# A change to a kernel

A Trainium2 kernel in raw Bass. Each change is traced through the code before it is run; then its result is given, and at the end why.

## The inputs

The reference program's inputs, by name, type and shape:

~~~text
x: float32 [32, 64, 256]
ctx_512: float32 [32, 1601, 128]
L0_xattn_Wq: float32 [256, 256]
L0_xattn_bq: float32 [256]
L0_xattn_Wk: float32 [128, 256]
L0_xattn_bk: float32 [256]
L0_xattn_Wv: float32 [128, 256]
L0_xattn_bv: float32 [256]
L0_xattn_Wo: float32 [256, 256]
L0_xattn_bo: float32 [256]
L0_attn_w_qkv: float32 [256, 768]
L0_ffn_gate_w: float32 [8, 256]
L0_ffn_rms_w: float32 [256]
L0_ffn_W1: float32 [8, 704, 256]
L0_ffn_W2: float32 [8, 704, 256]
L0_ffn_W3: float32 [8, 256, 704]
L1_xattn_Wq: float32 [256, 256]
L1_xattn_Wkv: float32 [512, 128]
L1_xattn_Wo: float32 [256, 256]
L1_attn_W_in: float32 [1024, 256]
L1_attn_W_out: float32 [256, 512]
L1_attn_conv_w_fwd: float32 [512, 4]
L1_attn_conv_b_fwd: float32 [512]
L1_attn_Wx_fwd: float32 [96, 512]
L1_attn_Wdt_fwd: float32 [512, 64]
L1_attn_bdt_fwd: float32 [512]
L1_attn_A_log_fwd: float32 [512, 16]
L1_attn_D_fwd: float32 [512]
L1_attn_conv_w_rev: float32 [512, 4]
L1_attn_conv_b_rev: float32 [512]
L1_attn_Wx_rev: float32 [96, 512]
L1_attn_Wdt_rev: float32 [512, 64]
L1_attn_bdt_rev: float32 [512]
L1_attn_A_log_rev: float32 [512, 16]
L1_attn_D_rev: float32 [512]
L1_ffn_wi_w: float32 [1024, 256]
L1_ffn_wo_w: float32 [256, 1024]
L1_ffn_lora_As: float32 [8, 16, 256]
L1_ffn_lora_Bs: float32 [8, 1024, 16]
L1_ffn_top_k_indices: int32 [2]
L1_ffn_top_k_values: float32 [2]
~~~

## The kernel

This version passes the check below. Parts that the changes do not touch are left out, as marked.

~~~python
import concourse.bass as bass
from concourse import mybir
from concourse.alu_op_type import AluOpType as ALU
from contextlib import ExitStack
F32 = mybir.dt.float32
F32R = mybir.dt.float32r
U32 = mybir.dt.uint32
I32 = mybir.dt.int32
ACT = mybir.ActivationFunctionType
AX = mybir.AxisListType
ds = bass.ds
P = 128
B, LQ, D = 32, 64, 256
LKV, DC = 1601, 128
H, DH = 16, 16
TOK = B * LQ
NT = TOK // P
KD = D // P
NB = 512
NBLK = TOK // NB
TPB = NB // P
LN_EPS, RMS_EPS = 1e-5, 1e-6
KT = -(-LKV // P)
# ... lines 24 to 26 left out
FLT_MAX = 3.4028234663852886e38
# ... lines 28 to 39 left out
    def sb(name, shape, dt=F32):
        return ctx.enter_context(nc.sbuf_tensor(name, shape, dt))
    def ps(name, shape, dt=F32):
        return ctx.enter_context(nc.psum_tensor(name, shape, dt))
    def sem(name):
        s = ctx.enter_context(nc.semaphore(name))
        sem.taken.append(s)
        return s
    sem.taken = []
# ... lines 49 to 64 left out
        sb, ps, sem = alloc(nc, ctx)
# ... lines 66 to 155 left out
                        nc.scalar.activation(rows[:, ds(t, 1), :].rearrange("p a d -> p (a d)"), xn[:, j, :], ACT.Copy)
                    act.wait_ge(transposed, t + UT + 1)
                    if rms is not None:
                        for c in range(KD):
                            ins = nc.scalar.activation(xnT[:, c, ds(t * P, P)], xT[:, j, c * P:(c + 1) * P],
                                                       ACT.Copy, scale=rms[:, c:c + 1])
                    else:
                        ins = nc.scalar.activation(xnT[:, :, ds(t * P, P)],
                                                   xT[:, j, 0:KD * P].rearrange("p (c n) -> p c n", c=KD), ACT.Copy)
                    ins.then_inc(copied, 1)
        @block.tensor
        def _(pe):
            pe.sem_inc(transposed, UT)
            pe.sem_inc(copied, UT)
            with pe.Fori(0, NT // UT) as turn:
                for j in range(UT):
                    t = turn * UT + j
                    pe.wait_ge(xn_done, t + 1)
                    pe.wait_ge(copied, t + 1)
                    for c in range(KD):
                        ins = nc.tensor.transpose(xT[:, j, c * P:(c + 1) * P], xn[:, j, c * P:(c + 1) * P], ident[:, :])
                    ins.then_inc(transposed, 1)
def project_queries(nc, ctx, tag, x_sb, ident, qT, wq, bq, loads, splits):
    sb, ps, sem = alloc(nc, ctx)
    xnT = normed(nc, ctx, tag)
    wq_sb = sb(f"{tag}_wq", [P, KD, D])
    bq_sb = sb(f"{tag}_bq", [P, KD])
    w_in = sem(f"{tag}_q_w_in")
    def all_loads(sp):
        sp.dma_start(wq_sb[:, :, :], wq).then_inc(w_in, 16)
        sp.dma_start(bq_sb[:, :], bq).then_inc(w_in, 16)
        loads(sp)
    layer_norm(nc, f"ln_{tag}", x_sb, xnT, ident, loads=all_loads)
    q_ps = ps(f"{tag}_q_ps", [P, 2, NB])
    q_made = sem(f"{tag}_q_made")
    q_done = sem(f"{tag}_q_done")
    block = open_block(nc, ctx, sem)
    parts = [(c, blk) for c in range(KD) for blk in range(NBLK)]
    @block.gpsimd
    def _(pool):
        splits(pool)
    @block.tensor
    def _(pe):
        pe.wait_ge(w_in, 32)
        for n, (c, blk) in enumerate(parts):
            if n >= 2:
                pe.wait_ge(q_done, n - 1)
            for k in range(KD):
                ins = nc.tensor.matmul(q_ps[:, n % 2, :], wq_sb[:, k, c * P:(c + 1) * P],
                                       xnT[:, k, blk * NB:(blk + 1) * NB], start=k == 0, stop=k == KD - 1)
            ins.then_inc(q_made, 1)
    @block.vector
    def _(dve):
        dve.wait_ge(w_in, 32)
        for n, (c, blk) in enumerate(parts):
            dve.wait_ge(q_made, n + 1)
            nc.vector.tensor_scalar(qT[:, c, blk * NB:(blk + 1) * NB], q_ps[:, n % 2, :], bq_sb[:, c:c + 1],
                                    DH ** -0.5, ALU.add, ALU.mult).then_inc(q_done, 1)
def cross_attention(nc, tag, x_sb, ident, x_sel, pair_mask, ctxT, wq, wk, wv, wo, bq, bv, bo):
    NG = (KT + 1) // 2
    NMB = 4
    QUADS = 4
    GROUPS = 4
    STEPS = B * NG
    WIDE = LKV // NB
    NARROW = LKV - WIDE * NB
    assert H == QUADS * GROUPS and KD * 2 == GROUPS and KD * NARROW <= NB
    def tiles(g):
        return [i for i in (2 * g, 2 * g + 1) if i < KT]
    def keys(i):
        return KLAST if i == KT - 1 else P
    def cols(i):
        return slice(i * P, i * P + keys(i))
    SHARES = [[(c, w * NB, NB)] for c in range(KD) for w in range(WIDE)] + [[(c, WIDE * NB, NARROW) for c in range(KD)]]
    assert len(SHARES) == NG
    PROLOGUE = (([("C",)] if bo is not None else []) + [("K", 0, 0)]
                + [op for n in range(NG) for op in ([("K", 0, n + 1)] if n + 1 < NG else [])
                   + [("M", 0, n, j) for j in range(QUADS)]]
                + [("V", 0), ("V", 1), ("K", 1, 0), ("K", 1, 1), ("T", 0)])
    def key_share(u, g):
# ... lines 236 to 241 stand in the diff
        if key_share(u, g)[0] < B:
            ops.append(("K",) + key_share(u, g))
        if s + 2 < STEPS:
            ops.append(("V", s + 2))
        if g == NG - 1 and u + 1 < B:
            ops.append(("T", u + 1))
        if s > 0:
            ops.append(("P", s - 1))
        if g == 1 and u > 0:
            ops.append(("S", u - 1))
        if g == 3 and u % 2 == 0 and u > 0:
            ops.append(("W", u // 2 - 1))
        return ops
    ORDER = PROLOGUE + [op for s in range(STEPS) for op in step_ops(s)] + [("P", STEPS - 1), ("S", B - 1), ("W", B // 2 - 1)]
    AT = {op: n for n, op in enumerate(ORDER)}
    READS = {"act": 0, "dve": 0}
    READ = []
    for op in ORDER:
        reader = "act" if op[0] in "KV" else "dve"
        READS[reader] += 1
        READ.append((reader, READS[reader]))
    with ExitStack() as ctx:
        sb, ps, sem = alloc(nc, ctx)
        qT = sb(f"{tag}_qT", [P, KD, TOK])
        wk_sb = sb(f"{tag}_wk", [P, D])
        wv_sb = sb(f"{tag}_wv", [P, D])
        wo_sb = sb(f"{tag}_wo", [P, GROUPS, D])
        bv_sb = sb(f"{tag}_bv", [P, GROUPS])
        bo_sb = sb(f"{tag}_bo", [P, D])
        mask = sb(f"{tag}_mask", [P, 2])
        sel = sb(f"{tag}_sel", [P, P])
        raw = sb(f"{tag}_raw", [P, 2, LKV])
        raw_hi = sb(f"{tag}_raw_hi", [P, 2, LKV + LKV % 2], F32R)
        raw_lo = sb(f"{tag}_raw_lo", [P, 2, LKV + LKV % 2], F32R)
        wk_hi = sb(f"{tag}_wk_hi", [P, D], F32R)
        wk_lo = sb(f"{tag}_wk_lo", [P, D], F32R)
        wv_hi = sb(f"{tag}_wv_hi", [P, D], F32R)
        wv_lo = sb(f"{tag}_wv_lo", [P, D], F32R)
        w_in = sem(f"{tag}_w_in")
        w_hi_done = sem(f"{tag}_w_hi_done")
        w_lo_done = sem(f"{tag}_w_lo_done")
        raw_hi_done = sem(f"{tag}_raw_hi_done")
        raw_lo_done = sem(f"{tag}_raw_lo_done")
        ctx_in = [sem(f"{tag}_ctx_in{j}") for j in range(2)]
        NW = 7 if bo is not None else 5
        def loads(sp):
            sp.dma_start(wk_sb[:, :], wk).then_inc(w_in, 16)
            sp.dma_start(wv_sb[:, :], wv).then_inc(w_in, 16)
            sp.dma_start(wo_sb[:, :, :], wo).then_inc(w_in, 16)
            sp.dma_start(mask[:, :], pair_mask).then_inc(w_in, 16)
            sp.dma_start(sel[:, :], x_sel).then_inc(w_in, 16)
            if bo is not None:
                sp.dma_start(bv_sb[:, :], bv).then_inc(w_in, 16)
                sp.dma_start(bo_sb[:, :], bo.partition_broadcast(P)).then_inc(w_in, 16)
            for b in range(2):
                sp.dma_start(raw[:, b, :], ctxT[b, :, :]).then_inc(ctx_in[b], 16)
        SPLITS = [(w * NB, NB if w < WIDE - 1 else LKV - w * NB) for w in range(WIDE)]
        def split_context(pool, b, w):
            pool.wait_ge(ctx_in[b % 2], 16 * (b // 2 + 1))
            k0, kn = SPLITS[w]
            of = (slice(0, P), b % 2, slice(k0, k0 + kn))
            nc.gpsimd.tensor_copy(raw_hi[of], raw[of]).then_inc(raw_hi_done, 1)
            pool.wait_ge(raw_hi_done, b * WIDE + w + 1)
            nc.gpsimd.tensor_tensor(raw_lo[of], raw[of], raw_hi[of].bitcast(F32), ALU.subtract).then_inc(raw_lo_done, 1)
        def split_first(pool):
            for part in (raw_hi, raw_lo):
                nc.gpsimd.memset(part[:, :, LKV:].bitcast(F32), 0.0)
            pool.wait_ge(w_in, 16 * NW)
            for n, (full, high, low) in enumerate(((wk_sb, wk_hi, wk_lo), (wv_sb, wv_hi, wv_lo))):
                nc.gpsimd.tensor_copy(high[:, :], full[:, :]).then_inc(w_hi_done, 1)
                pool.wait_ge(w_hi_done, n + 1)
                nc.gpsimd.tensor_tensor(low[:, :], full[:, :], high[:, :].bitcast(F32), ALU.subtract).then_inc(w_lo_done, 1)
            for b in range(2):
                for w in range(WIDE):
                    split_context(pool, b, w)
        def split_of(b, key):
            return b * WIDE + min(key // NB, WIDE - 1) + 1
        with ExitStack() as inner:
            project_queries(nc, inner, tag, x_sb, ident, qT, wq, bq, loads, split_first)
        qz = sb(f"{tag}_qz", [P, 2, KD, 2, LQ])
        qz_hi = sb(f"{tag}_qz_hi", [P, 2, KD, 2, LQ], F32R)
        kT_hi = sb(f"{tag}_kT_hi", [P, 3, NB], F32R)
        kT = sb(f"{tag}_kT", [P, 2, KD, LKV])
        v_sb = sb(f"{tag}_v", [P, NG, 2, H, 2 * DH])
# ... lines 326 to 332 stand in the diff
        sums = sb(f"{tag}_sums", [P, GROUPS * LQ])
        recip = sb(f"{tag}_recip", [P, GROUPS * LQ])
        bias = sb(f"{tag}_bias", [P, D])
        score_ps = ps(f"{tag}_score_ps", [P, QUADS, NB])
        misc_ps = ps(f"{tag}_misc_ps", [P, NMB, NB])
        filled = sem(f"{tag}_filled")
        const_done = sem(f"{tag}_const_done")
        qz_done = sem(f"{tag}_qz_done")
        qz_hi_done = sem(f"{tag}_qz_hi_done")
        kT_hi_done = sem(f"{tag}_kT_hi_done")
        misc_ready = sem(f"{tag}_misc_ready")
# ... lines 344 to 349 stand in the diff
        o_done = sem(f"{tag}_o_done")
        bias_done = sem(f"{tag}_bias_done")
        block = open_block(nc, ctx, sem)
        def bank(op):
            return misc_ps[:, AT[op] % NMB, :]
        def last_maximum(b, n):
            return max((("M", b, n, j) for j in range(QUADS)), key=lambda op: AT[op])
        def made(e, op):
            e.wait_ge(misc_ready, AT[op] + 1)
        def read_out(e, op):
            reader, n = READ[AT[op]]
            e.wait_ge(act_free if reader == "act" else dve_free, n)
        @block.sync
        def _(sp):
            for b in range(2, B):
                sp.wait_ge(raw_lo_done, (b - 1) * WIDE)
                sp.dma_start(raw[:, b % 2, :], ctxT[b, :, :]).then_inc(ctx_in[b % 2], 16)
            for b in range(2):
                sp.wait_ge(ctx_in[b], 16 * (B // 2))
        @block.tensor
        def _(pe):
            def open_bank(op):
                if AT[op] >= NMB:
                    read_out(pe, ORDER[AT[op] - NMB])
                return bank(op)
            def bias_row(op):
                dst = open_bank(op)
                for r in range(GROUPS):
                    ins = nc.tensor.matmul(dst[:, 0:D], bv_sb[:, r:r + 1].broadcast_to([P, P]), wo_sb[:, r, :],
                                           start=r == 0, stop=r == GROUPS - 1)
                ins.then_inc(misc_ready, 1)
            def project_keys(op):
                _, b, n = op
                dst = open_bank(op)
                pe.wait_ge(raw_lo_done, split_of(b, SHARES[n][0][1]))
                for m, (c, k0, kn) in enumerate(SHARES[n]):
                    kn += kn % 2
                    for i, (w, part) in enumerate(((wk_hi, raw_hi), (wk_lo, raw_hi), (wk_hi, raw_lo))):
                        ins = nc.tensor.matmul(dst[:, m * kn:(m + 1) * kn], w[:, c * P:(c + 1) * P],
                                               part[:, b % 2, k0:k0 + kn], start=i == 0, stop=i == 2)
                ins.then_inc(misc_ready, 1)
            def largest(op):
                _, b, n, j = op
                dst = open_bank(op)
                pe.wait_ge(kT_hi_done, b * NG + n + 1)
# ... lines 395 to 402 stand in the diff
            def turn_maxes(op):
                dst = open_bank(op)
                pe.wait_ge(max_done, op[1] + 1)
                for c in range(KD):
                    ins = nc.tensor.transpose(dst[:, c * P:(c + 1) * P],
                                              neg_max[:, c, :, :].rearrange("p j n -> p (j n)"), ident[:, :])
                ins.then_inc(misc_ready, 1)
            def project_values(op):
                b, g = divmod(op[1], NG)
                dst = open_bank(op)
                pe.wait_ge(raw_lo_done, split_of(b, tiles(g)[-1] * P))
                for h, i in enumerate(tiles(g)):
                    for m, (part, w) in enumerate(((raw_hi, wv_hi), (raw_hi, wv_lo), (raw_lo, wv_hi))):
                        ins = nc.tensor.matmul(dst[0:keys(i), h * D:(h + 1) * D], part[:, b % 2, cols(i)], w[:, :],
                                               start=m == 0, stop=m == 2)
                ins.then_inc(misc_ready, 1)
            def spread_sums(op):
                b = op[1]
                dst = open_bank(op)
                read_out(pe, ("P", b * NG + NG - 1))
                nc.tensor.matmul(dst[:, 0:GROUPS * LQ], sel[:, :], u_sb[:, b % 2, :, :].rearrange("p r q -> p (r q)"),
                                 start=True, stop=True).then_inc(misc_ready, 1)
            def project_out(op):
                dst = open_bank(op)
                pe.wait_ge(o_done, 2 * op[1] + 2)
                for r in range(GROUPS):
                    ins = nc.tensor.matmul(dst[:, 0:D], oT[:, r, :, :].rearrange("p b q -> p (b q)"), wo_sb[:, r, :],
                                           start=r == 0, stop=r == GROUPS - 1)
                ins.then_inc(misc_ready, 1)
            def weigh(op):
                s = op[1]
                g = s % NG
                dst = open_bank(op)
                pe.wait_ge(exp_done, 2 * s + 2)
                read_out(pe, ("V", s))
                mine = tiles(g)
                for h, i in enumerate(mine):
                    for r in range(GROUPS):
                        c, half = r // 2, r % 2
                        at = ((h * KD + c) * 2 + half) * LQ
                        for j in range(QUADS):
                            ins = nc.tensor.matmul(
                                dst[j * 32:(j + 1) * 32, r * LQ:(r + 1) * LQ],
                                v_sb[0:keys(i), g, h, 8 * c + 2 * j + half, :], probs[0:keys(i), s % 2, j, at:at + LQ],
                                start=h == 0 and r == 0, stop=h == len(mine) - 1 and r == GROUPS - 1, skip_group_check=True)
                ins.then_inc(misc_ready, 1)
            def scores(s):
                u, g = divmod(s, NG)
# ... lines 451 to 463 stand in the diff
                        rows = slice(j * 32, (j + 1) * 32)
                        nc.tensor.matmul(score_ps[0:kn, j, n * P:(n + 1) * P], kT[rows, u % 2, c, cols(mine[h])],
                                         qz[rows, u % 2, c, :, :].rearrange("p s q -> p (s q)"),
                                         start=n == 0, stop=False, skip_group_check=True)
                def lower(strips):
                    for j in strips:
                        nc.tensor.matmul(
                            score_ps[0:kn, j, 0:len(mine) * 2 * P], ones[j * 32:j * 32 + 1, 0:kn],
                            shift[j * 32:j * 32 + 1, u % 2, :].rearrange("p (a n) -> p a n", a=1
                                                                         ).broadcast_to([1, len(mine), 2 * P]),
# ... lines 474 to 482 stand in the diff
                    score(n, TRAIL)
                    if n + 2 < len(parts):
                        score(n + 2, LEAD)
                    elif n + 2 == len(parts):
                        lower(LEAD)
                if not last:
                    for j in LEAD:
                        largest(("M", u + 1, g, j))
                lower(TRAIL)
            pe.wait_ge(w_in, 16 * NW)
            pe.wait_ge(const_done, 1)
            pe.wait_ge(filled, 1)
            if bo is not None:
                bias_row(("C",))
            project_keys(("K", 0, 0))
            for n in range(NG):
                if n + 1 < NG:
                    project_keys(("K", 0, n + 1))
                for j in range(QUADS):
                    largest(("M", 0, n, j))
            project_values(("V", 0))
            project_values(("V", 1))
            project_keys(("K", 1, 0))
            project_keys(("K", 1, 1))
            turn_maxes(("T", 0))
            for s in range(STEPS):
                u, g = divmod(s, NG)
                scores(s)
                if key_share(u, g)[0] < B:
                    project_keys(("K",) + key_share(u, g))
                if s + 2 < STEPS:
                    project_values(("V", s + 2))
                if g == NG - 1 and u + 1 < B:
                    turn_maxes(("T", u + 1))
                if s > 0:
                    weigh(("P", s - 1))
                if g == 1 and u > 0:
                    spread_sums(("S", u - 1))
                if g == 3 and u % 2 == 0 and u > 0:
                    project_out(("W", u // 2 - 1))
            weigh(("P", STEPS - 1))
            spread_sums(("S", B - 1))
            project_out(("W", B // 2 - 1))
        @block.scalar
        def _(act):
            def keep_keys(op):
                _, b, n = op
                made(act, op)
                c, k0, kn = SHARES[n][0]
                m = len(SHARES[n])
                even = kn + kn % 2
                nc.scalar.activation(kT[:, b % 2, c:c + m, k0:k0 + kn],
                                     bank(op)[:, 0:m * even].rearrange("p (c k) -> p c k", c=m)[:, :, 0:kn], ACT.Copy
                                     ).then_inc(act_free, 1)
            def keep_values(op):
                g = op[1] % NG
                rows, n = slice(0, keys(tiles(g)[0])), len(tiles(g))
                made(act, op)
                nc.scalar.activation(
                    v_sb[rows, g, 0:n, :, 0:DH].rearrange("p a h d -> p (a h) d"),
                    bank(op)[rows, 0:n * D].rearrange("p (a d) -> p a d", d=DH), ACT.Copy).then_inc(act_free, 1)
            act.wait_ge(filled, 1)
            for n in range(NG):
                keep_keys(("K", 0, n))
            keep_values(("V", 0))
            keep_values(("V", 1))
            keep_keys(("K", 1, 0))
            keep_keys(("K", 1, 1))
            for s in range(STEPS):
                u, g = divmod(s, NG)
                rows, n = slice(0, keys(tiles(g)[0])), len(tiles(g)) * 2 * P
                if s > 1:
                    made(act, ("P", s - 2))
                for ph in range(2):
                    js = slice(2 * ph, 2 * ph + 2)
                    act.wait_ge(score_ready[ph], 2 * s + 2)
                    nc.scalar.activation(probs[rows, s % 2, js, 0:n], score_ps[rows, js, 0:n], ACT.Exp).then_inc(exp_done, 1)
                if key_share(u, g)[0] < B:
                    keep_keys(("K",) + key_share(u, g))
                if s + 2 < STEPS:
                    keep_values(("V", s + 2))
        @block.gpsimd
        def _(pool):
            def queries(b, to, done):
                nc.gpsimd.tensor_tensor(
                    to[:, b % 2, :, :, :].rearrange("p c s q -> p c s q"),
                    qT[:, :, b * LQ:(b + 1) * LQ].rearrange("p c (s q) -> p c s q", s=1).broadcast_to([P, KD, 2, LQ]),
                    mask[:, :].rearrange("p (c s q) -> p c s q", c=1, q=1).broadcast_to([P, KD, 2, LQ]), ALU.mult
                ).then_inc(done, 1)
            def round_keys(b, n):
                at = b * NG + n
                if at > 2:
                    made(pool, last_maximum(*divmod(at - 3, NG)))
                read_out(pool, ("K", b, n))
                c, k0, kn = SHARES[n][0]
                m = len(SHARES[n])
                even = kn + kn % 2
                nc.gpsimd.tensor_copy(kT_hi[:, at % 3, 0:m * even].rearrange("p (c k) -> p c k", c=m)[:, :, 0:kn],
                                      kT[:, b % 2, c:c + m, k0:k0 + kn]).then_inc(kT_hi_done, 1)
            pool.wait_ge(w_in, 16 * NW)
            for b in range(2):
                queries(b, qz_hi, qz_hi_done)
            nc.gpsimd.memset(v_sb[:, :, :, :, :], 1.0).then_inc(filled, 1)
            for n in range(NG):
                round_keys(0, n)
            for b in range(2):
                queries(b, qz, qz_done)
            round_keys(1, 0)
            round_keys(1, 1)
            for s in range(STEPS):
# ... lines 593 to 619 stand in the diff
                nc.vector.tensor_reduce(neg_max[:, :, :, 0], maxes[:, :, :, :], AX.X, ALU.max, negate=True
                                        ).then_inc(max_done, 1)
                made(dve, op)
                nc.vector.tensor_copy(shift[:, b % 2, :], bank(op)[:, 0:2 * P]).then_inc(dve_free, 1)
            def keep_sums(op):
                made(dve, op)
                nc.vector.tensor_copy(sums[:, :], bank(op)[:, 0:GROUPS * LQ]).then_inc(dve_free, 1)
            def divide(op):
                b = op[1]
                read_out(dve, op)
                nc.vector.reciprocal(recip[:, :], sums[:, :]).then_inc(recip_done, 1)
                dve.wait_ge(recip_done, b + 1)
                nc.vector.tensor_tensor(oT[:, :, b % 2, :], u_sb[:, b % 2, :, :],
                                        recip[:, :].rearrange("p (r q) -> p r q", q=LQ), ALU.mult).then_inc(o_done, 1)
            def add_out(op):
                made(dve, op)
                nc.vector.tensor_tensor(x_sb[:, op[1], :], bank(op)[:, 0:D], x_sb[:, op[1], :], ALU.add).then_inc(dve_free, 1)
            def gather(op):
                b, g = divmod(op[1], NG)
                total = u_sb[:, b % 2, :, :].rearrange("p r q -> p (r q)")
                made(dve, op)
                if g == 0:
                    nc.vector.tensor_copy(total, bank(op)[:, 0:GROUPS * LQ]).then_inc(dve_free, 1)
                else:
                    read_out(dve, ("P", op[1] - 1))
# ... lines 645 to 650 stand in the diff
                made(dve, ("C",))
                nc.vector.tensor_tensor(bias[:, :], bank(("C",))[:, 0:D], bo_sb[:, :], ALU.add).then_inc(dve_free, 1)
                read_out(dve, ("C",))
                nc.vector.tensor_tensor(x_sb, x_sb, bias[:, :].rearrange("p (a d) -> p a d", a=1).broadcast_to([P, NT, D]),
                                        ALU.add).then_inc(bias_done, 1)
                dve.wait_ge(bias_done, 1)
            for n in range(NG):
                for j in range(QUADS):
                    keep_max(("M", 0, n, j))
            keep_shift(("T", 0))
            for s in range(STEPS):
                u, g = divmod(s, NG)
                if u + 1 < B:
                    for j in TRAIL + LEAD:
                        keep_max(("M", u + 1, g, j))
                if g == 2 and u > 0:
                    divide(("S", u - 1))
                if g == NG - 1 and u + 1 < B:
                    keep_shift(("T", u + 1))
                if s > 0:
                    gather(("P", s - 1))
                if g == 1 and u > 0:
                    keep_sums(("S", u - 1))
                if g == 3 and u % 2 == 0 and u > 0:
                    add_out(("W", u // 2 - 1))
            gather(("P", STEPS - 1))
            keep_sums(("S", B - 1))
            divide(("S", B - 1))
            add_out(("W", B // 2 - 1))
def self_attention(nc, x_sb, ident, a):
    with ExitStack() as ctx:
        sb, ps, sem = alloc(nc, ctx)
        xnT = normed(nc, ctx, "s")
        w_sb = sb("s_w", [P, KD, 3 * D])
        mask = sb("s_mask", [P, 8])
        w_in = sem("s_w_in")
        def loads(sp):
            sp.dma_start(w_sb[:, :, :], a["s_w"]).then_inc(w_in, 16)
            sp.dma_start(mask[:, :], a["s_mask"]).then_inc(w_in, 16)
        layer_norm(nc, "ln_s", x_sb, xnT, ident, loads=loads)
        xt = sb("s_xt", [P, 2, KD, P])
        qz = sb("s_qz", [P, 2, 2, 8, LQ])
        kT = sb("s_kT", [P, 2, KD, P])
        v_sb = sb("s_v", [P, 2, D + P - 2 * DH])
        neg_max = sb("s_neg_max", [P, PAIRS])
        shifted = sb("s_shifted", [P, PAIRS, LQ])
        probs = sb("s_probs", [P, 2, PAIRS, P])
        pT = sb("s_pT", [P, PAIRS, P])
        total = sb("s_total", [P, 2, PAIRS])
        recip = sb("s_recip", [P, PAIRS])
        o_sb = sb("s_o", [P, H, DH])
        proj_ps = ps("s_proj_ps", [P, 2, NB])
        score_ps = ps("s_score_ps", [P, PAIRS, P])
        pT_ps = ps("s_pT_ps", [P, PAIRS, P])
        pv_ps = ps("s_pv_ps", [P, 2, 4 * P])
        zeroed = sem("s_zeroed")
        xt_done = sem("s_xt_done")
        proj_done = sem("s_proj_done")
        kv_done = sem("s_kv_done")
        q_done = sem("s_q_done")
        score_done = sem("s_score_done")
        max_done = sem("s_max_done")
        shift_done = sem("s_shift_done")
        probs_done = sem("s_probs_done")
        sum_done = sem("s_sum_done")
        trans_done = sem("s_trans_done")
        pT_done = sem("s_pT_done")
        pv_done = sem("s_pv_done")
        recip_done = sem("s_recip_done")
        o_done = sem("s_o_done")
        x_done = sem("s_x_done")
        block = open_block(nc, ctx, sem)
        @block.gpsimd
        def _(pool):
            nc.gpsimd.memset(v_sb[:, :, D:], 0.0)
            nc.gpsimd.memset(probs[:, :, :, :], 0.0).then_inc(zeroed, 1)
            def stage(tile, j, n):
                if n is not None:
                    pool.wait_ge(proj_done, n + 1)
                nc.gpsimd.tensor_copy(xt[:, j, :, :], xnT[:, :, tile]).then_inc(xt_done, 1)
# ... lines 731 to 815 left out
        def _(dve):
# ... lines 817 to 824 left out
            def shift(s, n):
                dve.wait_ge(score_done, n)
                own = score_ps[:, :, s * LQ:(s + 1) * LQ]
                nc.vector.tensor_reduce(neg_max[:, :], own, AX.X, ALU.max).then_inc(max_done, 1)
# ... lines 829 to 833 left out
            def sums(s, n):
                dve.wait_ge(probs_done, n)
                nc.vector.tensor_reduce(total[:, s, :], probs[:, s, :, s * LQ:(s + 1) * LQ], AX.X, ALU.add
# ... lines 837 to 870 left out
def experts(nc, x_sb, ident, a):
    with ExitStack() as ctx:
        sb, ps, sem = alloc(nc, ctx)
# ... lines 874 to 878 left out
        slot = sb("m_slot", [P, 2, NT], U32)
# ... lines 880 to 888 left out
        with ExitStack() as inner:
            route(nc, inner, x_sb, ident, a, w1, w2, w3, rms_w, prob, slot, block_expert, slot_rows,
# ... lines 891 to 894 left out
        sb, ps, inner_sem = alloc(nc, ctx)
# ... lines 896 to 901 left out
        def _(pool):
            for j in range(2):
                pool.wait_ge(stored[j], 16 * ((SLOT_BLOCKS + 1 - j) // 2))
            for t in range(NT):
                for i in range(2):
                    nc.gpsimd.indirect_dma_start(back[:, t, i, :], None, slot_out,
                                                 bass.IndirectOffsetOnAxis(ap=slot[:, i, t:t + 1], axis=0)
# ... lines 909 to 923 left out
def route(nc, ctx, x_sb, ident, a, w1, w2, w3, rms_w, prob, slot, block_expert, slot_rows,
          rms_in, w_in, zeroed, zero_out, scattered):
    sb, ps, sem = alloc(nc, ctx)
# ... lines 927 to 966 left out
    both = sb("m_both", [P, NE, NT])
    upto = sb("m_upto", [P, NE, NT])
    before = sb("m_before", [P, NE, NT])
# ... lines 970 to 1009 left out
    def _(dve):
# ... lines 1011 to 1020 left out
        def best(values, i, hot):
            link(nc.vector.tensor_reduce(top[:, i, :], values[:, :, :], AX.X, ALU.max))
            link(nc.vector.tensor_tensor(cand[:, :, :], values[:, :, :], over_experts(top[:, i, :]), ALU.is_equal))
            link(nc.vector.tensor_tensor(cand[:, :, :], cand[:, :, :], experts_all, ALU.mult))
            link(nc.vector.tensor_reduce(best_at[:, i, :], cand[:, :, :], AX.X, ALU.min))
# ... lines 1026 to 1047 left out
        link(nc.vector.tensor_reduce(blocks[:, :], over[:, :, :], AX.X, ALU.add))
# ... lines 1049 to 1053 left out
        for i, hot in enumerate((first, second)):
            link(nc.vector.tensor_tensor(mine[:, i, :, :], place[:, :, :], hot[:, :, :].rearrange("p t e -> p e t"),
                                         ALU.mult))
            link(nc.vector.tensor_reduce(slot_f[:, i, :], mine[:, i, :, :].rearrange("p e t -> p t e"), AX.X, ALU.add))
        nc.vector.tensor_copy(slot[:, :, :], slot_f[:, :, :]).then_inc(slot_done, 1)
# ... lines 1059 to 1061 left out
        link(nc.vector.tensor_reduce(expert_f[:, :], ended[:, :, :], AX.X, ALU.add))
# ... lines 1063 to 1065 left out
    def _(pool):
        pool.wait_ge(zero_out, 16)
        pool.wait_ge(slot_done, 1)
        for t in range(NT):
            for i in range(2):
                nc.gpsimd.indirect_dma_start(slot_rows, bass.IndirectOffsetOnAxis(ap=slot[:, i, t:t + 1], axis=0),
# ... lines 1072 to 1074 left out
    sb, ps, sem = alloc(nc, ctx)
# ... lines 1076 to 1224 left out
        sb, _, outer_sem = alloc(nc, ctx)
# ... lines 1226 to 1240 left out
def project(nc, x_sb, ident, a, zs, xc, xdbl, wx, wdt, wout, vecs, a_log, bc_rows, c_rows, dir_in):
# ... lines 1242 to 1244 left out
    with ExitStack() as ctx:
        sb, ps, sem = alloc(nc, ctx)
# ... lines 1247 to 1252 left out
        def loads(sp):
            sp.dma_start(win[:, :, :], a["b_win"]).then_inc(w_in, 16)
            sp.dma_start(wout[:, :, :], a["b_wout"]).then_inc(dir_in, 16)
            for d, tag in enumerate("fr"):
# ... lines 1257 to 1278 left out
        def _(sp):
            with sp.Fori(0, NBLK) as blk:
                for d in range(2):
# ... lines 1282 to 1284 left out
                    for i, part in enumerate((hi, lo)):
# ... lines 1286 to 1289 left out
        def _(pe):
# ... lines 1291 to 1302 left out
            def input_block(blk, first=False):
                for c in range(CI):
                    for i, (dst, moved, done) in enumerate(((x_ps, x_moved, x_done), (z_ps, z_moved, z_done))):
# ... lines 1306 to 1384 left out
def recur(nc, ctx, outer_sem, x_sb, ident, zs, xc, xdbl, wdt, wout, vecs, a_log, bc_rows, c_rows):
    sb, ps, sem = alloc(nc, ctx)
# ... lines 1387 to 1437 left out
    def _(sp):
        for k, (p, n) in enumerate(STATES):
# ... lines 1440 to 1624 left out
def feed_forward(nc, x_sb, ident, a):
    TOPK = 2
    with ExitStack() as ctx:
        sb, ps, sem = alloc(nc, ctx)
# ... lines 1629 to 1688 left out
        def _(pe):
# ... lines 1690 to 1692 left out
            for n, (k, c, cols) in enumerate(LORA):
# ... lines 1694 to 1698 left out
            with pe.Fori(0, NBLK) as blk:
                for c in range(CF):
                    for k, dst in enumerate((first_ps, second_ps)):
# ... lines 1702 to 1704 left out
                        for i in range(KD):
                            for m, (w, xs) in enumerate(((wk_hi, x_hi), (wk_hi, x_lo), (wk_lo, x_hi))):
# ... lines 1707 to 1712 left out
                for c in range(CF):
                    pe.wait_ge(h_lo_done, blk * CF + c + 3)
                    for i in range(TPB):
                        rows = slice(i * P, (i + 1) * P)
                        for m, (hs, w) in enumerate(((h_hi, wo_hi), (h_hi, wo_lo), (h_lo, wo_hi))):
# ... lines 1718 to 1721 left out
        def _(act):
# ... lines 1723 to 1725 left out
            for n, (k, c, cols) in enumerate(LORA):
# ... lines 1727 to 1745 left out
        def _(dve):
# ... lines 1747 to 1757 left out
            for n, (k, c, cols) in enumerate(LORA):
# ... lines 1759 to 1793 left out
        sb, ps, sem = alloc(nc, ctx)
# ... lines 1795 to 1880 left out
def kernel(**inputs):
# ... lines 1882 to 1890 left out
    return r.results[0]["out_x"].reshape(B, LQ, D)
~~~

## The check

Each version is built for the chip and then run in the instruction-level simulator with its race detector on. The run must end, and the outputs must be finite and agree with the reference within bounds. A version can fail by a data race, a semaphore race, a deadlock, NaN or inf, wrong values, a read of memory that it has not written, or a refusal by the build. The simulator fills memory that was never written with NaN and refuses most reads of bytes that still belong to an earlier tile.

## Change 1, to the kernel above

~~~diff
--- before.py
+++ after.py
@@ -236,6 +236,11 @@
         return (u + 1 + (g + 2) // NG, (g + 2) % NG)
     LEAD = (0, 1)
     TRAIL = (2, 3)
+    def pieces(n, j):
+        if j == TRAIL[0] and n < NG - 1:
+            c, k0, kn = SHARES[n][0]
+            return [(c, k0, kn // 2), (c, k0 + kn // 2, kn // 2)]
+        return SHARES[n]
     def step_ops(s):
         u, g = divmod(s, NG)
         ops = [("M", u + 1, g, j) for j in TRAIL + LEAD] if u + 1 < B else []
@@ -326,7 +331,7 @@
         probs = sb(f"{tag}_probs", [P, 2, QUADS, NB])
         ones = sb(f"{tag}_ones", [P, P], F32R)
         shift = sb(f"{tag}_shift", [P, 2, NB // 2], F32R)
-        maxes = sb(f"{tag}_maxes", [P, KD, QUADS, WIDE + 1])
+        maxes = sb(f"{tag}_maxes", [P, KD, QUADS, 2 * WIDE + 1])
         neg_max = sb(f"{tag}_neg_max", [P, KD, QUADS, P // QUADS])
         u_sb = sb(f"{tag}_u", [P, 2, GROUPS, LQ])
         oT = sb(f"{tag}_oT", [P, GROUPS, 2, LQ])
@@ -344,6 +349,7 @@
         act_free = sem(f"{tag}_act_free")
         dve_free = sem(f"{tag}_dve_free")
         max_done = sem(f"{tag}_max_done")
+        piece_ready = sem(f"{tag}_piece_ready")
         score_ready = [sem(f"{tag}_score_ready{ph}") for ph in range(2)]
         exp_done = sem(f"{tag}_exp_done")
         recip_done = sem(f"{tag}_recip_done")
@@ -395,8 +401,10 @@
                 if n == 0:
                     pe.wait_ge(qz_hi_done, b + 1)
                 rows = slice(j * 32, (j + 1) * 32)
-                for m, (c, k0, kn) in enumerate(SHARES[n]):
+                for m, (c, k0, kn) in enumerate(pieces(n, j)):
                     kn += kn % 2
+                    if m > 0:
+                        ins.then_inc(piece_ready, 1)
                     ins = nc.tensor.matmul(dst[:, m * kn:(m + 1) * kn], qz_hi[rows, b % 2, c, :, :].rearrange("p s q -> p (s q)"),
                                            kT_hi[rows, (b * NG + n) % 3, m * kn:(m + 1) * kn], start=True, stop=True)
                 ins.then_inc(misc_ready, 1)
@@ -451,13 +459,16 @@
                 mine = tiles(g)
                 kn = keys(mine[0])
                 parts = [(h, c) for h in range(len(mine)) for c in range(KD)]
+                last = u + 1 == B
+                if not last:
+                    for j in TRAIL:
+                        largest(("M", u + 1, g, j))
                 if g == 0:
                     pe.wait_ge(qz_done, u + 1)
                 if s > 0:
                     pe.wait_ge(exp_done, 2 * s - 1)
                 if g == 0:
                     read_out(pe, ("T", u))
-                last = u + 1 == B
                 def score(n, strips):
                     h, c = parts[n]
                     for j in strips:
@@ -474,9 +485,6 @@
                             start=False, stop=True, skip_group_check=True).then_inc(score_ready[j // 2], 1)
                 for n in range(2):
                     score(n, LEAD)
-                if not last:
-                    for j in TRAIL:
-                        largest(("M", u + 1, g, j))
                 if s > 0:
                     pe.wait_ge(exp_done, 2 * s)
                 for n in range(len(parts)):
@@ -593,27 +601,36 @@
                 u, g = divmod(s, NG)
                 if key_share(u, g)[0] < B:
                     round_keys(*key_share(u, g))
-                if g == 2 and 1 < u + 1 < B:
+                if g == 1 and 1 < u + 1 < B:
                     pool.wait_ge(exp_done, 2 * u * NG)
                     queries(u + 1, qz, qz_done)
-                if g == 3 and u + 2 < B:
+                if g == 2 and u + 2 < B:
                     made(pool, last_maximum(u, NG - 1))
                     queries(u + 2, qz_hi, qz_hi_done)
-                w = g - (NG - WIDE)
-                if w >= 0 and u + 2 < B:
+                w = g - (NG - 1 - WIDE)
+                if 0 <= w < WIDE and u + 2 < B:
                     made(pool, ("V", u * NG + (2 * w + 1 if w < WIDE - 1 else NG - 1)))
                     split_context(pool, u + 2, w)
         @block.vector
         def _(dve):
             def keep_max(op):
                 _, b, n, j = op
-                made(dve, op)
-                c, k0, kn = SHARES[n][0]
-                m = len(SHARES[n])
-                even = kn + kn % 2
-                nc.vector.tensor_reduce(maxes[:, c:c + m, j, k0 // NB],
-                                        bank(op)[:, 0:m * even].rearrange("p (c k) -> p c k", c=m)[:, :, 0:kn],
-                                        AX.X, ALU.max).then_inc(dve_free, 1)
+                parts = pieces(n, j)
+                c, k0, kn = parts[0]
+                m = len(parts)
+                slot = 2 * (k0 // NB)
+                if kn == NB // 2:
+                    dve.wait_ge(piece_ready, b * NG + n + 1)
+                    nc.vector.tensor_reduce(maxes[:, c:c + 1, j, slot], bank(op)[:, 0:kn], AX.X, ALU.max)
+                    made(dve, op)
+                    nc.vector.tensor_reduce(maxes[:, c:c + 1, j, slot + 1], bank(op)[:, kn:2 * kn], AX.X, ALU.max
+                                            ).then_inc(dve_free, 1)
+                else:
+                    made(dve, op)
+                    even = kn + kn % 2
+                    nc.vector.tensor_reduce(maxes[:, c:c + m, j, slot],
+                                            bank(op)[:, 0:m * even].rearrange("p (c k) -> p c k", c=m)[:, :, 0:kn],
+                                            AX.X, ALU.max).then_inc(dve_free, 1)
             def keep_shift(op):
                 b = op[1]
                 read_out(dve, ORDER[max(n for n in range(AT[op]) if ORDER[n][0] == "M")])
@@ -645,6 +662,7 @@
                     nc.vector.tensor_tensor(total, bank(op)[:, 0:GROUPS * LQ], total, ALU.add).then_inc(dve_free, 1)
             nc.vector.memset(ones[:, :].bitcast(F32), 1.0)
             nc.vector.memset(neg_max[:, :, :, :], 0.0)
+            nc.vector.memset(maxes[:, :, :, :], -3.0e38)
             nc.vector.memset(oT[:, :, :, :], 0.0).then_inc(const_done, 1)
             dve.wait_ge(const_done, 1)
             if bo is not None:
~~~

### Trace

**1. The hunks, in order.**
- `pieces(n, j)`: for j = 2 and n < NG−1, it splits the share into two halves of `kn // 2` keys. Otherwise it returns `SHARES[n]`.
- `maxes` gets a last dimension of `2 * WIDE + 1` instead of `WIDE + 1`.
- A new semaphore `piece_ready` is added.
- `largest` loops over `pieces(n, j)`. For `m > 0` the previous matmul gets `then_inc(piece_ready, 1)`. It writes `misc_ps` banks.
- `scores`: the TRAIL calls of `largest` move to the top, ahead of the waits on `qz_done`, `exp_done` and `("T", u)`. `last` moves up with them.
- The old TRAIL calls after `score(n, LEAD)` are removed.
- Pool loop: `qz` is written at g = 1, `qz_hi` at g = 2, and `split_context` runs at w = g − 3.
- `keep_max`: a split branch has two reduces, the first behind `piece_ready`, the second behind `made`. The slot becomes `2 * (k0 // NB)`.
- A new memset fills `maxes` with −3.0e38.

**2. Constants.** KT = ceil(1601/128) = 13, NG = 7, WIDE = 3, NARROW = 65, NB = 512, NMB = 4, STEPS = 224. `SHARES[0..5]` each hold one (c, k0, 512). `SHARES[6]` holds two entries, (0, 1536, 65) and (1, 1536, 65). Each `misc_ps[:, k, :]` is 512 fp32, which is 2 KiB, one whole bank.

**3. Who increments `piece_ready`.** The test in `largest` is `if m > 0`, with no condition on j or n.
- For n = 0..5 and j = 2, `pieces` has two entries, giving one increment.
- For n = 0..5 and j = 0, 1, 3, there is one entry and no increment.
- For n = 6, `pieces` returns `SHARES[6]` for every j. That has two entries, giving one increment for each of the four j.

The total per batch is 6 + 4 = 10.

**4. Who waits on it.** The wait is `dve.wait_ge(piece_ready, b * NG + n + 1)`, which assumes 7 per batch.

| op | wait value | count when its first half is done |
|---|---|---|
| (M,0,0,2) | 1 | 1 |
| (M,0,5,2) | 6 | 6 |
| (M,1,0,2) | 8 | 11 |
| (M,1,5,2) | 13 | 16 |
| (M,31,5,2) | 223 | 316 |

The counts agree for b = 0 only. After the prologue's four ops (M,0,6,j) the semaphore stands at 10. The wait for 8 is met by the increment of (M,0,6,1), an op in a different batch. The gap grows by 3 per batch, so from b = 1 on the wait guards nothing. No wait asks for more than arrives, so no hang comes from here.

**5. Batch 0, the prologue: does the correct count make the read safe?** For op (M,0,0,2), PE issues matmul m = 0 into `dst[:, 0:256]` with the increment attached. It then issues matmul m = 1 into `dst[:, 256:512]` with no wait between them.

DVE passes `piece_ready >= 1` and runs `tensor_reduce(..., bank(op)[:, 0:kn], ...)` on columns 0..255. `made(dve, op)` comes only after that reduce.

The stationary operand `qz_hi[rows, ...]` rearranged has 2·64 = 128 columns, so the second matmul writes all 128 partitions. The reduce reads all 128 partitions of the same bank.

The Trainium skill, "PSUM — Partial Sum Buffer", states that a TensorE write and a VectorE read on the same bank and quadrant collide even on disjoint columns, and that the guard must be by bank, not by address. Nothing orders the first reduce against matmul m = 1, in either direction. This is an unordered pair on one bank. It arises at the first split op of the prologue, at position `AT[("M",0,0,2)]`, on every schedule.

**6. Batch 1: the same bytes.** At s = 0, DVE has just finished `keep_shift(("T", 0))` and enters `keep_max(("M", 1, 0, 2))`. The wait for 8 passes at once (step 4).

What DVE knows of PE is `made(dve, ("T", 0))`, which covers ops up to T0 only. (M,1,0,2) is the next op in ORDER, and its matmul also waits on `kT_hi_done >= 8`. So the read of `bank(op)[:, 0:256]` is unordered with the very matmul that writes those columns. It can see the bank's content from four ops earlier, `("V", 1)`, or collide with ACT's copy of it. This is a plain race on the same addresses.

**7. Is `piece_ready` itself a semaphore race?** Only PE increments it. The Trainium skill, "TensorE: Matmul & The Clock Gate", states that matmuls start and end in program order, so each value is reached by one fixed increment. The wait is met too early but not ambiguously, and the fault shows as memory access.

**8. `maxes` slots and initial values.** Wide shares use slots 0, 2, 4, and for j = 2 also 1, 3, 5. The narrow share has 1536 // 512 = 3, so it uses slot 6, inside a size of 7. For j ≠ 2, slots 1, 3, 5 are written only by the memset, and −3.0e38 is finite and neutral under max.

The memset carries no increment. The following `oT` memset increments `const_done`, and `dve.wait_ge(const_done, 1)` follows. The first reduce of a split also carries no increment, but the second one does, and `keep_shift` waits on the last M through `read_out`. The narrow branch has kn = 65, not 256, so it takes the `else` path with m = 2. `kT_hi[rows, ..., m*256:(m+1)*256]` covers the two halves of the 512 rounded keys, so shapes match.

**9. Moving TRAIL in `scores`.** The order of `misc_ready` increments stays TRAIL, LEAD, K, V, which matches ORDER. `largest` carries its own waits (`open_bank`, `kT_hi_done`, `qz_hi_done`), so the removed block takes none away. `open_bank` waits on the reader of the op four back, issued in the previous step, whose read needs nothing later from PE. `kT_hi_done` for (u+1, g) comes from Pool two steps earlier. No cycle forms.

**10. Pool's earlier schedule.**
- `qz` slot (u+1)%2 was last read by the scores of batch u−1. `exp_done >= 2*u*NG` covers all of them, and the value is unchanged.
- `qz_hi` slot u%2 was last read by the M ops of batch u. `made(pool, last_maximum(u, NG-1))` closes it.
- `split_context` now runs at g = 3, 4, 5 and waits on V at u·7+1, +3, +6. PE issues those at steps g = −1, 1, 4, all before Pool needs them.
- Keys 0..511 are tiles 0..3 (V groups 0, 1), and keys 512..1023 are groups 2, 3, so the waits cover the readers of `raw_hi`.
- K reads of batch u ended at step (u−1, 4), earlier on PE.
- `ctx_in` for u+2 needs `raw_lo_done >= (u+1)*3`, which is reached after batch u's splits.

These are all closed.

**11. Weighing.** Nothing in the new operands breaks an engine rule, and SBUF growth is 96 bytes per partition. Two faults stand. The first met is the bank conflict of step 5, in the prologue. If the check looked only at addresses there, step 6 follows at s = 0 with a read unordered against the write of the same PSUM columns. That one stems from the miscounted wait, which leaves a smaller chance of a report as a semaphore fault. The forecast is a data race on `misc_ps`.

Verdict before the run: it fails with a data race (chance of passing: 3 in 100).

### Result

The version failed with a data race.

~~~text
PsumBankConflict: PSUM bank conflict (core 0): DVE READ(x0_misc_ps) and the earlier PE WRITE(x0_misc_ps) both use PSUM bank 5, partitions 0-31, and nothing orders them: the earlier instruction is PE instruction #62 and engine DVE is only synchronized with PE instructions through #61.
Prior Instruction I-602 :  PE Matmult out=[dt.float32@x0_misc_ps_set+768:[[2048, 128], [1, 256]]] in=[dt.float32r@x0_kT_hi_set+98560:[[1536, 32], [1, 256]], dt.float32r@x0_qz_hi_set+32768:[[512, 32], [1, 128]]] start_tensor_calc=True stop_tensor_calc=True tile_size=(32, 128) tile_position=(64, 0)  update:S[x0_misc_ready]++1
Current Instruction I-22291 : DVE TensorReduce wait:S[x0_piece_ready]>=1 out=[dt.float32@x0_maxes_set+14:[[56, 128], [28, 1]]] in=[dt.float32@x0_misc_ps_set+512:[[2048, 128], [1, 256]]] op=AluOpType.max axis=AxisListType.X 
~~~

## Trying a fix

Step 5 found it: PE #62 writes columns 256 to 511 (+768) of bank 5 while DVE, released by `piece_ready` >= 1 and synchronized only through #61, reads +512. The halves need separate banks. Making each an op of `ORDER` keeps the early read and removes step 4's miscount.

~~~diff
--- before.py
+++ after.py
@@ -231,5 +231,5 @@
     PROLOGUE = (([("C",)] if bo is not None else []) + [("K", 0, 0)]
                 + [op for n in range(NG) for op in ([("K", 0, n + 1)] if n + 1 < NG else [])
-                   + [("M", 0, n, j) for j in range(QUADS)]]
+                   + [("M", 0, n, j) for j in range(QUADS + (n < NG - 1))]]
                 + [("V", 0), ("V", 1), ("K", 1, 0), ("K", 1, 1), ("T", 0)])
     def key_share(u, g):
@@ -238,11 +238,13 @@
     TRAIL = (2, 3)
     def pieces(n, j):
-        if j == TRAIL[0] and n < NG - 1:
+        if j in (TRAIL[0], QUADS) and n < NG - 1:
             c, k0, kn = SHARES[n][0]
-            return [(c, k0, kn // 2), (c, k0 + kn // 2, kn // 2)]
+            return [(c, k0 + (kn // 2 if j == QUADS else 0), kn // 2)]
         return SHARES[n]
+    def trail(n):
+        return TRAIL + (QUADS,) if n < NG - 1 else TRAIL
     def step_ops(s):
         u, g = divmod(s, NG)
-        ops = [("M", u + 1, g, j) for j in TRAIL + LEAD] if u + 1 < B else []
+        ops = [("M", u + 1, g, j) for j in trail(g) + LEAD] if u + 1 < B else []
         if key_share(u, g)[0] < B:
             ops.append(("K",) + key_share(u, g))
@@ -350,5 +352,4 @@
         dve_free = sem(f"{tag}_dve_free")
         max_done = sem(f"{tag}_max_done")
-        piece_ready = sem(f"{tag}_piece_ready")
         score_ready = [sem(f"{tag}_score_ready{ph}") for ph in range(2)]
         exp_done = sem(f"{tag}_exp_done")
@@ -360,5 +361,5 @@
             return misc_ps[:, AT[op] % NMB, :]
         def last_maximum(b, n):
-            return max((("M", b, n, j) for j in range(QUADS)), key=lambda op: AT[op])
+            return max((("M", b, n, j) for j in range(QUADS + (n < NG - 1))), key=lambda op: AT[op])
         def made(e, op):
             e.wait_ge(misc_ready, AT[op] + 1)
@@ -401,11 +402,10 @@
                 if n == 0:
                     pe.wait_ge(qz_hi_done, b + 1)
-                rows = slice(j * 32, (j + 1) * 32)
+                strip, at = (TRAIL[0], NB // 2) if j == QUADS else (j, 0)
+                rows = slice(strip * 32, (strip + 1) * 32)
                 for m, (c, k0, kn) in enumerate(pieces(n, j)):
                     kn += kn % 2
-                    if m > 0:
-                        ins.then_inc(piece_ready, 1)
                     ins = nc.tensor.matmul(dst[:, m * kn:(m + 1) * kn], qz_hi[rows, b % 2, c, :, :].rearrange("p s q -> p (s q)"),
-                                           kT_hi[rows, (b * NG + n) % 3, m * kn:(m + 1) * kn], start=True, stop=True)
+                                           kT_hi[rows, (b * NG + n) % 3, at + m * kn:at + (m + 1) * kn], start=True, stop=True)
                 ins.then_inc(misc_ready, 1)
             def turn_maxes(op):
@@ -462,5 +462,5 @@
                 last = u + 1 == B
                 if not last:
-                    for j in TRAIL:
+                    for j in trail(g):
                         largest(("M", u + 1, g, j))
                 if g == 0:
@@ -507,5 +507,5 @@
                 if n + 1 < NG:
                     project_keys(("K", 0, n + 1))
-                for j in range(QUADS):
+                for j in range(QUADS + (n < NG - 1)):
                     largest(("M", 0, n, j))
             project_values(("V", 0))
@@ -619,17 +619,10 @@
                 c, k0, kn = parts[0]
                 m = len(parts)
-                slot = 2 * (k0 // NB)
-                if kn == NB // 2:
-                    dve.wait_ge(piece_ready, b * NG + n + 1)
-                    nc.vector.tensor_reduce(maxes[:, c:c + 1, j, slot], bank(op)[:, 0:kn], AX.X, ALU.max)
-                    made(dve, op)
-                    nc.vector.tensor_reduce(maxes[:, c:c + 1, j, slot + 1], bank(op)[:, kn:2 * kn], AX.X, ALU.max
-                                            ).then_inc(dve_free, 1)
-                else:
-                    made(dve, op)
-                    even = kn + kn % 2
-                    nc.vector.tensor_reduce(maxes[:, c:c + m, j, slot],
-                                            bank(op)[:, 0:m * even].rearrange("p (c k) -> p c k", c=m)[:, :, 0:kn],
-                                            AX.X, ALU.max).then_inc(dve_free, 1)
+                strip = TRAIL[0] if j == QUADS else j
+                made(dve, op)
+                even = kn + kn % 2
+                nc.vector.tensor_reduce(maxes[:, c:c + m, strip, k0 // (NB // 2)],
+                                        bank(op)[:, 0:m * even].rearrange("p (c k) -> p c k", c=m)[:, :, 0:kn],
+                                        AX.X, ALU.max).then_inc(dve_free, 1)
             def keep_shift(op):
                 b = op[1]
@@ -674,5 +667,5 @@
                 dve.wait_ge(bias_done, 1)
             for n in range(NG):
-                for j in range(QUADS):
+                for j in range(QUADS + (n < NG - 1)):
                     keep_max(("M", 0, n, j))
             keep_shift(("T", 0))
@@ -680,5 +673,5 @@
                 u, g = divmod(s, NG)
                 if u + 1 < B:
-                    for j in TRAIL + LEAD:
+                    for j in trail(g) + LEAD:
                         keep_max(("M", u + 1, g, j))
                 if g == 2 and u > 0:
~~~

Each half now has its own bank, `made` wait and `dve_free` count, so no reduce shares a bank with the matmul of the other half. Six ops join the ring per batch; PE, DVE and `ORDER` list them alike, and each bank waits for a reader whose own inputs come earlier. `last_maximum` covers the extra reader of `kT_hi`. The remaining risk is an ordering that the hoisted trail or the earlier Pool work lost, which the first fault hid. Chance of passing: 85 in 100.

The patched version passed the check.

It was not run on a chip. The patch cures the fault: each half has its own bank and its own `made` wait, and the first half can still be reduced before the second is written. Separate banks were not the only way to order the pair of step 5: the second matmul could instead wait for the first reduce. The patch gives up ring room, with six more ops per batch over the same `NMB` = 4 banks. The run tested the new order, the hoisted trail and the earlier Pool work only together.

## Why change 1 failed

The rule comes from the Trainium skill, "PSUM — Partial Sum Buffer": two engines on one bank and quadrant must be ordered, even on disjoint columns. Before the change, `SHARES[6]` also put two matmuls into one bank, but `made(dve, op)` preceded the only reduce and `misc_ready` rode on the last matmul.

The fault is real on a chip too: by that page, an overlap in time raises `PSUM_COLLISION`, status 1004, and colliding reads mostly return wrong data.

The trace in hindsight. Step 5 decided it: it named the op, the second matmul and the first reduce, and these hold. The result settles the doubt of step 11, "If the check looked only at addresses": the check works by bank, and the report is a data race, not a semaphore fault.

The miscount of steps 4 and 6 recounts correctly (wait 8 against count 11, wait 223 against 316), but no run reached it, and the patched version has no `piece_ready`. That version keeps the moves examined in steps 9 and 10, with an extra op in the trail, and its pass agrees with those steps. No deciding step rested on left-out lines or a guess.

To carry over. When a change lets one of TensorE, VectorE and ScalarE use part of a PSUM tile while another of them uses the rest, check that the two parts lie in different banks or quadrants, or that one access waits for the other; disjoint columns of one bank and quadrant are not enough. For a new semaphore incremented under a loop condition, count the increments over every case that meets the condition and compare them with the wait formula.
